# Rescheduling a four-layer GNN kernel: splitting edge weights one step at a time, earlier table parts, staggered W2 loads, and an earlier finish for the last node block

A Trainium2 kernel in raw Bass, reviewed for correctness before it was run.

## The reference

~~~python
import numpy as np
import jax
import jax.numpy as jnp
def _softmax(x, axis=-1):
    return jax.nn.softmax(x, axis=axis)
def _gelu(x):
    return jax.nn.gelu(x, approximate=True)
def _silu(x):
    return jax.nn.silu(x)
def _sigmoid(x):
    return jax.nn.sigmoid(x)
def _layernorm(x, axis=-1, eps=1e-05):
    m = jnp.mean(x, axis=axis, keepdims=True)
    v = jnp.var(x, axis=axis, keepdims=True)
    return (x - m) / jnp.sqrt(v + eps)
def _scatter_add(tgt, idx, src, axis=0):
    return tgt.at[idx].add(src)
def _segment_sum(src, seg, n):
    return jax.ops.segment_sum(src, seg, n)
kernel_name = 'mk_gnn_resnorm_d1_gnn_r8_422397'
def setup_inputs(seed: int=0):
    np.random.seed(seed)
    _w = jnp.asarray
    def _rec_inputs():
        import jax
        import jax.numpy as jnp
        _gk = jax.random.key(seed)
        x = -6.415e-05 + 1 * jax.random.normal(jax.random.fold_in(_gk, 1), (1250, 512), jnp.float32)
        src = jax.random.randint(jax.random.fold_in(_gk, 2), (40000,), 0, 1250, jnp.int32)
        dst = jax.random.randint(jax.random.fold_in(_gk, 3), (40000,), 0, 1250, jnp.int32)
        _o = jnp.argsort(dst, stable=True)
        src = src[_o]
        dst = dst[_o]
        edge_weight1 = -0.00598325 + 0.997157 * jax.random.normal(jax.random.fold_in(_gk, 12), (40000, 1), jnp.float32)
        return (x, src, dst, edge_weight1)
    x, src, dst, edge_weight1 = _rec_inputs()
    def _L0_gnn_setup():
        import jax, jax.numpy as jnp
        import numpy as np
        N, D, E, L = (2500, 512, 20000, 4)
        BN_EPS = 1e-05
        def _gine_layer(x, src, dst, edge_attr, eps, We, be, W1, b1, gamma, beta, W2, b2):
            e = edge_attr @ We + be
            m = jax.nn.relu(x[src] + e)
            agg = jax.ops.segment_sum(m, dst, num_segments=x.shape[0])
            h = ((1.0 + eps) * x + agg) @ W1 + b1
            mu = jnp.mean(h, axis=0)
            var = jnp.mean(jnp.square(h - mu), axis=0)
            h = (h - mu) * jax.lax.rsqrt(var + BN_EPS) * gamma + beta
            h = jax.nn.relu(h)
            return jax.nn.relu(h @ W2 + b2)
        key = jax.random.key(seed)
        ks = jax.random.split(key, 10)
        x = jax.random.normal(ks[0], (N, D), dtype=jnp.float32)
        edge_index = jax.random.randint(ks[1], (2, E), 0, N, dtype=jnp.int64)
        edge_attr = jax.random.normal(ks[2], (E, 1), dtype=jnp.float32)
        s1 = 1.0 / np.sqrt(D)
        params = {'eps': jnp.zeros((L,), jnp.float32), 'We': jax.random.normal(ks[3], (L, 1, D), jnp.float32) * 1.0, 'be': jnp.zeros((L, D), jnp.float32), 'W1': jax.random.normal(ks[4], (L, D, D), jnp.float32) * s1, 'b1': jnp.zeros((L, D), jnp.float32), 'gamma': jnp.ones((L, D), jnp.float32), 'beta': jnp.zeros((L, D), jnp.float32), 'W2': jax.random.normal(ks[5], (L, D, D), jnp.float32) * s1, 'b2': jnp.zeros((L, D), jnp.float32)}
        return {'x': x, 'edge_index': edge_index, 'edge_attr': edge_attr, **params}
    _L0_gnn_all = _L0_gnn_setup()
    _L0_gnn_in = {k: v for k, v in _L0_gnn_all.items() if k in ('eps', 'We', 'be', 'W1', 'b1', 'gamma', 'beta', 'W2', 'b2')}
    del _L0_gnn_all
    return {'x': x, 'src': src, 'dst': dst, 'edge_weight1': edge_weight1, 'L0_gnn_eps': _L0_gnn_in['eps'], 'L0_gnn_We': _L0_gnn_in['We'], 'L0_gnn_be': _L0_gnn_in['be'], 'L0_gnn_W1': _L0_gnn_in['W1'], 'L0_gnn_b1': _L0_gnn_in['b1'], 'L0_gnn_gamma': _L0_gnn_in['gamma'], 'L0_gnn_beta': _L0_gnn_in['beta'], 'L0_gnn_W2': _L0_gnn_in['W2'], 'L0_gnn_b2': _L0_gnn_in['b2']}
def reference(x, src, dst, edge_weight1, L0_gnn_eps, L0_gnn_We, L0_gnn_be, L0_gnn_W1, L0_gnn_b1, L0_gnn_gamma, L0_gnn_beta, L0_gnn_W2, L0_gnn_b2):
    import jax
    import jax.numpy as jnp
    def _L0_gnn_ref(x, edge_index, edge_attr, eps, We, be, W1, b1, gamma, beta, W2, b2):
        import jax, jax.numpy as jnp
        import numpy as np
        N, D, E, L = (2500, 512, 20000, 4)
        BN_EPS = 1e-05
        def _gine_layer(x, src, dst, edge_attr, eps, We, be, W1, b1, gamma, beta, W2, b2):
            e = edge_attr @ We + be
            m = jax.nn.relu(x[src] + e)
            agg = jax.ops.segment_sum(m, dst, num_segments=x.shape[0])
            h = ((1.0 + eps) * x + agg) @ W1 + b1
            mu = jnp.mean(h, axis=0)
            var = jnp.mean(jnp.square(h - mu), axis=0)
            h = (h - mu) * jax.lax.rsqrt(var + BN_EPS) * gamma + beta
            h = jax.nn.relu(h)
            return jax.nn.relu(h @ W2 + b2)
        src, dst = (edge_index[0], edge_index[1])
        for l in range(L):
            x = _gine_layer(x, src, dst, edge_attr, eps[l], We[l], be[l], W1[l], b1[l], gamma[l], beta[l], W2[l], b2[l])
        return x
    edge_index = jnp.stack([src, dst])
    x = _layernorm(x + _L0_gnn_ref(x, edge_index, edge_weight1, L0_gnn_eps, L0_gnn_We, L0_gnn_be, L0_gnn_W1, L0_gnn_b1, L0_gnn_gamma, L0_gnn_beta, L0_gnn_W2, L0_gnn_b2), axis=-1)
    return x
_drawn_inputs = setup_inputs
def setup_inputs(seed=0):
    import zlib
    import numpy as np
    out = dict(_drawn_inputs(seed))
    spreads = {'L0_gnn_eps': (0.0, 2.0),
     'L0_gnn_be': (0.0, 0.1),
     'L0_gnn_b1': (0.0, 2.0),
     'L0_gnn_gamma': (1.0, 0.2),
     'L0_gnn_beta': (0.0, 0.1),
     'L0_gnn_b2': (0.0, 0.1)}
    factors = {}
    for name, (base, spread) in spreads.items():
        noise = np.random.default_rng([zlib.crc32(name.encode()), seed]).standard_normal(out[name].shape)
        drawn = base * np.exp(spread * noise) if base else spread * noise
        out[name] = jnp.asarray(drawn.astype(out[name].dtype))
    for name, factor in factors.items():
        out[name] = (out[name] * factor).astype(out[name].dtype)
    return out
~~~

## The kernel before

This version passed the check below.

Parts that the change does not touch are left out, as marked.

~~~python
import itertools
import numpy as np
import concourse.bass as bass
from concourse import mybir
from contextlib import ExitStack
def gnn_layers(nc, x_pad, src_t, src_late, dst_t, w_t, We, be, W1, W2, b2, vectors, eps, out):
    fp32 = mybir.dt.float32
    bf16 = mybir.dt.bfloat16
    fp32r = mybir.dt.float32r
    i32 = mybir.dt.int32
    ALU = mybir.AluOpType
    ACT = mybir.ActivationFunctionType
    P = 128
    L, D, _ = W1.shape
    C = D // P
    N = out.shape[0]
    BLOCKS = x_pad.shape[0] // P
    T_PAD = src_t.shape[1]
    EDGES = 32 * N
    WIN, RUN, MARGIN = 32, 4, 16
    PAIR = 16
    WINDOWS = PAIR // RUN
    STEP = 2 * PAIR
    HALF = P // 2
    T = -(-EDGES // P)
    LAST = T - (BLOCKS - 1) * STEP
    assert T_PAD == BLOCKS * STEP and STEP * P == P * EDGES // N
    QUADS = STEP // 4
    EPS = 1e-05
    TAIL = N - (BLOCKS - 1) * P + MARGIN
    WARM = 4
    GAP = 3
    GUARD = 2 * P
    PLACED = HALF + 2 * MARGIN
    table = nc.dram_tensor("node_table", (N, D), fp32, kind="Internal").ap()
# ... lines 36 to 41 left out
    RUNS = list(range(0, PAIR, RUN))
    FULL = quads_of(0, RUNS, PAIR, [4] * 4) + quads_of(1, RUNS, PAIR, [4] * 4)
    PARTS = 2
    PRODUCTS = [(part, b) for part in range(PARTS) for b in range(BLOCKS)]
    SHORT = LAST - PAIR
    SHORT_RUNS = [-(-SHORT * g // WINDOWS) for g in range(WINDOWS)]
    FINAL = quads_of(0, RUNS, PAIR, [4] * 4) + quads_of(1, SHORT_RUNS, SHORT, [SHORT - 6, 3, 2, 1])
# ... lines 49 to 52 left out
    STEPS = [FULL] * (BLOCKS - 1) + [FINAL]
# ... lines 54 to 59 left out
    ON_PE = [[{STEPS[i][q][-1][1] for q in pe_quads(l, i)} for i in range(BLOCKS)] for l in range(L)]
    PE_TILES = [[(i, q) for i in range(BLOCKS) for q in pe_quads(l, i)] for l in range(L)]
    BY_TILE = sorted((STEPS[i][q][-1][1], i % 2, i, q) for i, q in PE_TILES[-1])
    COLUMNS = {(i, q): k for k, (_, _, i, q) in enumerate(BY_TILE)}
    assert all(place in COLUMNS for tiles in PE_TILES for place in tiles)
    PE_DONE = [sum(len(tiles) for tiles in PE_TILES[:l]) for l in range(L + 1)]
# ... lines 66 to 78 left out
    SHARES = [shares_of(l) for l in range(L)]
    FROM_X = 4
    LANDINGS = [[[16 * sum(tile not in ON_PE[l][i] for _, tile, _ in quad) for quad in STEPS[i]]
# ... lines 82 to 87 left out
    with ctx:
        def sb(name, shape, dt=fp32):
            return ctx.enter_context(nc.sbuf_tensor(name, shape, dt))
        def sem(name):
            return ctx.enter_context(nc.semaphore(name))
# ... lines 93 to 109 left out
        uT = sb("uT", [P, C, P])
        src_all = sb("src_all", [P, T_PAD], i32)
        def early(c, k, n=T_PAD):
            return hT[:, c, GUARD + k:GUARD + k + n]
        dst_all = early(0, C * P).bitcast(i32)
        w_all = early(1, C * P)
        rest = early(2, C * P)
        starts = early(3, C * P)
        src_rows = hT[0:len(COLUMNS), 0, GUARD:GUARD + P]
        w_parts = sb("w_parts", [P, T_PAD + STEP, 3], bf16)
        w_parts_cur = sb("w_parts_cur", [P, STEP, 3], bf16)
        def onehot_bf(h):
            late = hT[:, h, GUARD - MARGIN + (BLOCKS - 2) * P:GUARD - MARGIN + BLOCKS * P]
            return late.bitcast(bf16).rearrange("p (t n) -> p t n", n=WIN)
        negw_all = sb("negw_all", [P, T_PAD])
        row_all = sb("row_all", [P, T_PAD])
        local_all = sb("local_all", [P, T_PAD])
        cols = sb("cols", [P, P])
        part = sb("part", [P, 1])
# ... lines 129 to 162 left out
        def pb(name, shape):
            return ctx.enter_context(nc.psum_tensor(name, shape, fp32))
# ... lines 165 to 185 left out
        iotas = sem("iotas")
        cleared = sem("cleared")
        prep = sem("prep")
        row_ready = sem("row_ready")
        base_spread = sem("base_spread")
        place_ready = sem("place_ready")
        w_cols_ready = [sem(f"w_cols_ready{h}") for h in range(2)]
        w_onehot_ready = [sem(f"w_onehot_ready{h}") for h in range(2)]
        w_summed = [sem(f"w_summed{h}") for h in range(2)]
        negw_ready = sem("negw_ready")
        w_parts_ready = sem("w_parts_ready")
        w_copied = sem("w_copied")
        bad_counted = sem("bad_counted")
        bad_summed = sem("bad_summed")
        w_shifted = sem("w_shifted")
        w_placed = sem("w_placed")
        w_sum_ready = sem("w_sum_ready")
# ... lines 203 to 270 left out
        SLOW_SUMS = 8
# ... lines 272 to 276 left out
        WRITES = 16 * sum(len(real_rows(b)) for b in range(BLOCKS))
        PARAMS = 16 * 5
# ... lines 279 to 282 left out
        SPREADS = -(-len(COLUMNS) // C)
        ORDER = [BLOCKS - 1] + list(range(BLOCKS - 1))
        MORE_WRITES = WRITES + 16 * len(real_rows(ORDER[-1]))
        HALVES = [slice(0, D // 2), slice(D // 2, D)]
        def y_half(h):
            return y_ps[(BLOCKS - 1 + h) % 3][:, HALVES[h]]
        FEW = 2
        GROUPS = [slice(0, FEW), slice(FEW, C)]
        LAG = 4
        AHEAD = 3
        HR_ORDER = [(m, c) for g in GROUPS for m in range(AHEAD) for c in range(C)[g]]
        HR_ORDER += [(m, c) for m in range(AHEAD, BLOCKS) for c in range(C)]
        def hi_part(k):
            b = ORDER[k]
            nc.scalar.copy(table_parts[:, 0, b, :], table_stage(b)).then_inc(hi_ready, 1)
        def lo_part(engine, ops, k, n, ready):
            b = ORDER[k]
            engine.wait_ge(hi_ready, n + k + 1)
            ops.tensor_tensor(table_parts[:, 1, b, :], table_stage(b), table_parts[:, 0, b, :],
                              ALU.subtract).then_inc(ready, 1)
        x_order = [BLOCKS // 2 - 1] + list(range(BLOCKS // 2 - 1))
        block = ctx.enter_context(nc.Block())
        @block.sync
        def _(sp):
            sp.dma_start(src_all[:, :], src_t).then_inc(src_loaded, 16)
            sp.dma_start(dst_all[:, :], dst_t).then_inc(dst_loaded, 16)
            sp.dma_start(w_all[:, :], w_t).then_inc(w_loaded, 16)
            sp.dma_start(be_bc[:, :], be[0:1, :].to_broadcast([P, D])).then_inc(be_loaded, 16)
            sp.dma_start(We_bc[:, :], We[0:1, :].to_broadcast([P, D])).then_inc(We_loaded, 16)
            x_blocks = x_pad.rearrange("(b p) d -> p b d", p=P)
            for k in x_order:
                sp.dma_start(x_now[:, 2 * k:2 * k + 2, :], x_blocks[:, 2 * k:2 * k + 2, :]).then_inc(x_loaded[k], 16)
            def write_block(b, part=slice(0, D)):
                for a, z, n in real_rows(b):
                    sp.dma_start(table[n:n + z - a, part], rows[a:z, STEP // 2 + b, part]).then_inc(table_written, 16)
            for k, b in enumerate(ORDER):
                sp.wait_ge(staged, k + 1)
                write_block(b)
            for l in range(L):
                sp.wait_ge(params_free, 3 * l + 3)
                sp.dma_start(eps_cur[:, :], eps[l:l + 1, :].to_broadcast([P, 1])).then_inc(params_loaded, 16)
                sp.dma_start(vec[:, :, :], vectors[l:l + 1, :, :, :].rearrange("o p v c -> p (o v) c")).then_inc(params_loaded, 16)
                sp.dma_start(W1_sb[:, :, :], W1[l:l + 1, :, :].rearrange("o (c p) d -> p (o c) d", p=P)).then_inc(params_loaded, 16)
                sp.dma_start(b2_bc[:, :], b2[l:l + 1, :].to_broadcast([P, D])).then_inc(params_loaded, 16)
                sp.dma_start(be_bc[:, :], be[l + 1:l + 2, :].to_broadcast([P, D])).then_inc(params_loaded, 16)
                sp.wait_ge(quad_summed[7], BLOCKS * (l + 1))
                sp.dma_start(W2_sb, W2[l:l + 1, :, :].rearrange("o (c p) d -> p (o c) d", p=P)).then_inc(W2_loaded, 16)
                sp.wait_ge(bn_ready, 2 * l + 2)
                if l == L - 1:
                    for k in x_order:
                        sp.dma_start(x_now[:, 2 * k:2 * k + 2, :],
                                     x_blocks[:, 2 * k:2 * k + 2, :]).then_inc(x_reloaded[k], 16)
                    for k, b in enumerate(ORDER):
                        sp.wait_ge(ln_ready, k + 1)
                        for a, z, n in real_rows(b):
                            sp.dma_start(out[n:n + z - a, :], rows[a:z, b, :]).then_inc(out_written, 16)
                else:
                    sp.dma_start(We_bc[:, :], We[l + 1:l + 2, :].to_broadcast([P, D])).then_inc(We_loaded, 16)
                    for k, b in enumerate(ORDER[:-1]):
                        sp.wait_ge(staged, BLOCKS * (l + 1) + k + 1)
                        write_block(b)
                    sp.wait_ge(half_staged, l + 1)
                    write_block(ORDER[-1], HALVES[0])
                    sp.wait_ge(staged, BLOCKS * (l + 2))
                    write_block(ORDER[-1], HALVES[1])
            sp.wait_ge(table_written, WRITES + (L - 1) * MORE_WRITES)
            sp.wait_ge(out_written, WRITES)
        @block.gpsimd
        def _(pool):
# ... lines 352 to 360 left out
            def gather_quad(q, l, i, source, places):
                for slot, tile, _ in STEPS[i][q]:
# ... lines 363 to 365 left out
                    nc.gpsimd.indirect_dma_start(
                        rows[:, slot, :], None, source,
                        bass.IndirectOffsetOnAxis(places[:, t:t + 1], 0)).then_inc(landed[q], 16)
            pool.wait_ge(src_loaded, 16)
            pool.wait_ge(src_padded_ready, 1)
            for q in range(FROM_X):
                gather_quad(q, 0, 0, x_pad[:, :], src_padded)
            pool.wait_ge(flag_ready, 1)
            slow = pool.value_load(flag[0:1, 0:1], min_val=0, max_val=1)
            def layer_begins(l):
                pool.wait_ge(table_written, MORE_WRITES * l + WRITES)
                pool.wait_ge(x_updated, BLOCKS * l + 1)
            with pool.If(slow == 0):
                for l in range(L):
                    layer_begins(l)
                    for i in range(BLOCKS):
                        for q in range(FROM_X if l == 0 and i == 0 else 0, QUADS):
                            if i == 0 and q == QUADS // 2:
                                pool.wait_ge(lo_ready, BLOCKS * (l + 1))
                            pool.wait_ge(quad_summed[q], BLOCKS * l + i + 1)
                            gather_quad(q, l, i, table[:, :], src_all)
            with pool.Else():
                for q in range(FROM_X):
                    pool.wait_ge(landed[q], landed_count(q, 0, 0))
                for l in range(L):
                    layer_begins(l)
                    with pool.Fori(0, T) as t:
                        pool.wait_ge(slow_cols, T * l + t + 1)
                        pool.sem_inc(slow_waited, 1)
                        nc.gpsimd.indirect_dma_start(
                            rows[:, 0, :], None, table[:, :],
                            bass.IndirectOffsetOnAxis(src_one[:, 0:1], 0)).then_inc(slow_landed, 16)
                    pool.nop()
        @block.scalar
        def _(act):
            def move_parts(step, h):
                nc.scalar.copy(w_parts_cur[:, h * PAIR:(h + 1) * PAIR, :],
                               w_parts[:, STEP * step + h * PAIR:STEP * step + (h + 1) * PAIR, :]).then_inc(w_cols_ready[h], 1)
            def keep_consts():
                nc.scalar.copy(cols_ps, cols[:, 0:P])
                nc.scalar.copy(node_ps, node[:, :]).then_inc(consts_ready, 1)
            act.wait_ge(iotas, 1)
            keep_consts()
            act.wait_ge(be_loaded, 16)
            nc.scalar.copy(be_ps, be_bc[:, :])
            act.wait_ge(We_loaded, 16)
            nc.scalar.copy(We_ps[:, :], We_bc[:, :]).then_inc(We_ready, 1)
            act.wait_ge(src_turned, 1)
            nc.scalar.copy(src_rows, y_ps[1][0:len(COLUMNS), 0:P]).then_inc(src_rows_ready, 1)
            def keep_spread(m):
                act.wait_ge(src_spread, m + 1)
                k, z = C * m, min(C * m + C, len(COLUMNS))
# ... lines 418 to 423 left out
                    nc.scalar.mul(pair_w[:, h, :], w_ps[:, 3 * h:3 * h + 3], -1.0).then_inc(w_copied, 1)
            def next_w(b):
                act.wait_ge(w_copied, 2 * b)
                nc.scalar.copy(pair_w[:, 2, :], pair_w[:, 1, :]).then_inc(w_shifted, 1)
                act.wait_ge(w_shifted, b)
                copy_w(b)
            for m in range(3):
                keep_spread(m)
            for k in range(BLOCKS):
                act.wait_ge(staged, k + 1)
                hi_part(k)
                if k + 3 < SPREADS:
                    keep_spread(k + 3)
            for loaded in x_loaded:
                act.wait_ge(loaded, 16)
            def scale_u(n, i):
                act.wait_ge(block_summed, n + 1)
                nc.scalar.activation(u[:, :], x_now[:, i, :], ACT.Identity, scale=eps1[:, 0:1]).then_inc(u_scaled, 1)
            def slow_scale_u(n, i):
                act.wait_ge(block_summed, n + 1)
                nc.scalar.copy(w_sum_cur[:, :], w_sum[:, bass.ds(i, 1)])
                nc.scalar.activation(u[:, :], x_now[:, bass.ds(i, 1), :].rearrange("p o d -> p (o d)"),
                                     ACT.Identity, scale=eps1[:, 0:1]).then_inc(u_scaled, 1)
            def copy_pair(h, n, summed, value):
                act.wait_ge(block_summed, n + 1)
                act.wait_ge(summed, value)
                nc.scalar.copy(pair_sb[:, h, :], pair_ps[h][:, :]).then_inc(pair_copied[h], 1)
            def finish_block(n):
                act.wait_ge(block_summed, n + 2)
                act.wait_ge(h_summed, n + 1)
                nc.scalar.copy(uT[:, :, :], uT_ps[:, :, :]).then_inc(uT_copied, 1)
            def finish_h(n, i):
                act.wait_ge(h_summed, n + 2)
# ... lines 457 to 474 left out
            def edges(l):
                for i in range(BLOCKS):
                    n = BLOCKS * l + i
                    if 0 < i:
                        copy_pair(1, n - 1, quad_summed[7], n + 1)
                    if l == 0:
                        if 0 < i:
                            next_w(i)
                        else:
                            act.wait_ge(w_parts_ready, 1)
                            move_parts(0, 0)
                            move_parts(0, 1)
                            copy_w(0)
                        if i < BLOCKS - 1:
                            move_parts(i + 1, 0)
                            move_parts(i + 1, 1)
                    if 0 < i:
                        finish_block(n - 1)
                        nc.scalar.copy(carry[:, :], pair_sb[:, 1, :]).then_inc(carry_copied, 1)
                    scale_u(n, i)
                    copy_pair(0, n, quad_summed[3], n + 2)
                    if 0 < i:
                        finish_h(n - 1, i - 1)
# ... lines 498 to 501 left out
            def slow_edges(l):
                act.wait_ge(src_loaded, 16)
                act.wait_ge(negw_ready, 1)
                with act.Fori(0, T) as t:
                    act.wait_ge(slow_done, T * l + t + 1)
                    nc.scalar.copy(src_one[:, :], src_all[:, bass.ds(t, 1)])
                    nc.scalar.copy(row_one[:, :], row_all[:, bass.ds(t, 1)])
                    nc.scalar.copy(negw_one[:, :], negw_all[:, bass.ds(t, 1)]).then_inc(slow_cols, 1)
                with act.Fori(0, BLOCKS) as i:
                    n = BLOCKS * l + i
# ... lines 512 to 514 left out
            def dense(l):
# ... lines 516 to 534 left out
                def prepare_layer():
                    act.wait_ge(We_loaded, 16 * (l + 2))
                    nc.scalar.copy(We_ps[:, :], We_bc[:, :]).then_inc(We_ready, 1)
                relu_places = [0] + list(range(AHEAD, BLOCKS))
                if l == L - 1:
# ... lines 540 to 581 left out
        def _(dve):
            done = [0]
            def then_wait(ins):
                done[0] += 1
                ins.then_inc(prep, 1)
                dve.wait_ge(prep, done[0])
            nc.vector.memset(ones[:, :], 1.0)
            nc.vector.memset(eps_col[:, :], EPS)
            nc.vector.memset(pair_w[:, :, :], 0.0)
            nc.vector.memset(w_sum[:, :], 0.0)
            nc.vector.memset(w_parts[:, T_PAD:, :], 0.0)
            for s in w_summed + quad_summed + pair_copied + [carry_copied, block_summed, uT_copied, h_summed,
                                                             h_copied, slow_done, x_updated]:
                dve.sem_inc(s, 1)
            dve.wait_ge(src_loaded, 16)
            nc.vector.tensor_scalar(src_padded[:, :], src_all[:, 0:PAIR], float(MARGIN), None,
                                    ALU.add).then_inc(src_padded_ready, 1)
            dve.wait_ge(dst_loaded, 16)
            then_wait(nc.vector.tensor_scalar(row_all[:, :], dst_all[:, :], float(MARGIN), None, ALU.add))
            dve.sem_inc(row_ready, 1)
            dve.wait_ge(iotas, 1)
            then_wait(nc.vector.tensor_tensor(rest[:, :], row_all[:, :], starts[:, :], ALU.subtract))
            then_wait(nc.vector.tensor_scalar(local_all[:, :], rest[:, :], 0.0, None, ALU.is_lt))
            then_wait(nc.vector.scalar_tensor_tensor(rest[:, :], rest[:, :], float(PLACED - 1), local_all[:, :],
                                                     ALU.is_gt, ALU.add))
            dve.wait_ge(base_spread, 1)
# ... lines 608 to 616 left out
            for g, (a, z) in enumerate(zip(SHORT_RUNS, SHORT_RUNS[1:] + [T_PAD - whole])):
                last = local_of(whole + a, whole + z, z - a)
            then_wait(last)
            then_wait(nc.vector.scalar_tensor_tensor(rest[:, :], local_all[:, :], 0.0, rest[:, :], ALU.is_lt, ALU.add))
            nc.vector.scalar_tensor_tensor(rest[:, :], local_all[:, :], float(WIN - 1), rest[:, :],
                                           ALU.is_gt, ALU.add, accum_out=bad[:, :]).then_inc(bad_counted, 1)
# ... lines 623 to 643 left out
            dve.wait_ge(bad_summed, 1)
            then_wait(nc.vector.tensor_scalar(ok[:, :], pair_ps[1][:, 0:1], 0.0, None, ALU.is_equal))
            nc.vector.tensor_scalar(flag[:, :], ok[0:1, 0:1], 0.0, None, ALU.is_equal).then_inc(flag_ready, 1)
            nc.vector.tensor_scalar(mask_lo[:, :], node[:, :], 0.0, None, ALU.is_ge)
            windows = [slice(WIN * g, WIN * (g + 1)) for g in range(WINDOWS)]
            for g, at in enumerate(windows):
                last = nc.vector.tensor_scalar(place_in[at, :], part[at, :], float(-WIN * g), None, ALU.add)
            then_wait(last)
            nc.vector.scalar_tensor_tensor(mask[:, :], node[:, :], float(N), mask_lo[:, :], ALU.is_lt, ALU.mult)
            for g, at in enumerate(windows):
# ... lines 654 to 656 left out
                last = nc.vector.tensor_scalar(target[at, 2 * BLOCKS - 1:2 * BLOCKS], base_ps[at, first:first + 1],
                                               place_in[at, 0:1], None, ALU.add)
            then_wait(last)
            then_wait(nc.vector.tensor_tensor(target[:, :], target[:, :], starts[:, 0:T_PAD:PAIR], ALU.subtract))
            def w_onehots(b):
                for h in range(2):
                    dve.wait_ge(w_summed[h], b + 1)
                    make_onehot(onehot_bf(h), STEP * b + h * PAIR, PAIR).then_inc(w_onehot_ready[h], 1)
            def keep_w(b):
                dve.wait_ge(w_placed, b + 1)
                return nc.vector.tensor_reduce(w_sum[:, b:b + 1], w_sum_ps, mybir.AxisListType.X, ALU.add)
            dve.wait_ge(w_loaded, 16)
            then_wait(nc.vector.tensor_scalar(negw_all[:, :], w_all[:, :], -1.0, None, ALU.mult))
            dve.sem_inc(negw_ready, 1)
            dve.wait_ge(be_loaded, 16)
            for k, b in enumerate(ORDER):
                dve.wait_ge(x_loaded[b // 2], 16)
                nc.vector.tensor_tensor(table_stage(b), x_now[:, b, :], be_bc[:, :], ALU.add).then_inc(staged, 1)
            dve.wait_ge(staged, BLOCKS)
            dve.wait_ge(We_ready, 1)
            dve.sem_inc(params_free, 3)
            def first_parts():
                for k in range(BLOCKS):
                    lo_part(dve, nc.vector, k, 0, lo_ready)
            def split_w():
                left = negw_all
                for k in range(3):
                    then_wait(nc.vector.tensor_copy(w_parts[:, 0:T_PAD, k], left[:, :]))
                    if k < 2:
                        then_wait(nc.vector.tensor_tensor(rest[:, :], left[:, :], w_parts[:, 0:T_PAD, k], ALU.subtract))
                        left = rest
                dve.sem_inc(w_parts_ready, 1)
            def messages(q, l, i):
                dve.wait_ge(landed[q], landed_count(q, l, i))
                if l == 0 and i == 0 and q < FROM_X:
                    for slot, tile, _ in STEPS[i][q]:
                        if tile not in ON_PE[l][i]:
                            last = nc.vector.tensor_tensor(rows[:, slot, :], be_ps, rows[:, slot, :], ALU.add)
# ... lines 695 to 724 left out
            def bn_scales(l, g):
# ... lines 726 to 733 left out
                dve.wait_ge(bn_chain, 3 * (2 * l + g) + 3)
                nc.vector.tensor_tensor(bn_bias[:, f], vec[:, 2, f], bn_shift[:, f], ALU.subtract).then_inc(bn_ready, 1)
            def kept_stats(i):
                for c in range(C):
                    last = nc.vector.bn_stats(stats[:, c, i, :], hT[:, c, P * i:P * (i + 1)])
                return last
            def edge_step(l, i):
                n = BLOCKS * l + i
                for h in range(2):
                    dve.wait_ge(quad_summed[4 * h + 3], n + 1)
                    tiles = SHORT if i == BLOCKS - 1 and h == 1 else PAIR
                    make_onehot(onehot[:, h, 0:tiles, :], STEP * i + h * PAIR, tiles).then_inc(onehot_ready, 1)
                    for q in range(4 * h, 4 * h + 4):
                        messages(q, l, i)
                        if q in pe_quads(l, i):
                            k = PE_TILES[l].index((i, q)) + 2
                            if k < len(PE_TILES[l]):
                                make_src_onehot(l, k)
                        if q == 0 and l == 0 and i == 0:
                            first_parts()
                            split_w()
                            w_onehots(0)
                            make_place(0)
                        if q == 1 and l == 0 and i == 0:
                            dve.wait_ge(src_bc_ready, SPREADS)
                            make_src_onehot(l, 0)
                        if q == 2 and l == 0 and i == 0:
                            make_src_onehot(l, 1)
                        if q == 3 and l == 0:
                            keep_w(i).then_inc(w_sum_ready, 1)
                            dve.wait_ge(w_sum_ready, i + 1)
                        if q == 4 and i > 2:
                            dve.wait_ge(h_copied, n)
                            kept_stats(i - 1)
                        if q == 5 and i < BLOCKS - 1 and l == 0:
                            w_onehots(i + 1)
                        if q == (6 if i < BLOCKS - 1 else 4):
                            finish_u(n, w_sum[:, i:i + 1], u_ready)
                        if q == 6 and i < BLOCKS - 1:
                            dve.wait_ge(block_summed, n + 1)
                            make_place(i + 1)
                        if q == 7 and i == BLOCKS - 1:
                            dve.wait_ge(h_copied, n + 1)
                            kept_stats(i)
# ... lines 778 to 785 left out
            def edges(l):
# ... lines 787 to 792 left out
                for c in range(C):
# ... lines 794 to 797 left out
                    nc.vector.tensor_scalar(
                        hT[:, c, GUARD - MARGIN + (BLOCKS - 1) * P:GUARD - MARGIN + BLOCKS * P], last_h(c),
                        vec[:, 0, c:c + 1], None, ALU.add).then_inc(h_part_copied if c < C - 1 else h_copied, 1)
                    if c < C - 1:
                        dve.wait_ge(h_part_copied, (C - 1) * l + c + 1)
# ... lines 803 to 806 left out
                    nc.vector.bn_stats(stats[:, c, BLOCKS + 1, :],
                                       hT[:, c, GUARD - MARGIN + (BLOCKS - 1) * P:GUARD + N]).then_inc(stats_done, 1)
                    mean_and_variance(l, c)
                bn_scales(l, 1)
            def slow_edges(l):
                sums = rows[:, SLOW_SUMS:SLOW_SUMS + BLOCKS, :]
                dve.sem_inc(quad_summed[7], BLOCKS)
                if l == 0:
                    first_parts()
                    dve.wait_ge(src_bc_ready, SPREADS)
                    make_src_onehot(l, 0)
                dve.wait_ge(lo_ready, BLOCKS * (l + 1))
                for q in range(FROM_X):
                    dve.wait_ge(landed[q], landed_count(q, 0, 0))
                dve.wait_ge(table_written, MORE_WRITES * l + WRITES)
                nc.vector.memset(sums, 0.0).then_inc(slow_cleared, 1)
                dve.wait_ge(slow_cleared, l + 1)
                with dve.Fori(0, T) as t:
                    k0 = (2 + BLOCKS) * (T * l + t)
                    dve.wait_ge(slow_landed, 16 * (T * l + t + 1))
                    nc.vector.scalar_tensor_tensor(rows[:, 0, :], We_ps[:, :], negw_one[:, 0:1], rows[:, 0, :],
                                                   ALU.mult, ALU.max).then_inc(slow_chain, 1)
                    dve.wait_ge(slow_chain, k0 + 1)
                    nc.vector.scalar_tensor_tensor(rows[:, 1, :], We_ps[:, :], negw_one[:, 0:1], rows[:, 0, :],
                                                   ALU.mult, ALU.subtract).then_inc(slow_chain, 1)
                    for b in range(BLOCKS):
                        m = BLOCKS * (T * l + t) + b
# ... lines 834 to 837 left out
                        nc.vector.tensor_tensor(sums[:, b, :], sums[:, b, :], y_ps[0][:, :],
                                                ALU.subtract).then_inc(slow_chain, 1)
                    dve.wait_ge(slow_chain, k0 + 2 + BLOCKS)
                    dve.sem_inc(slow_done, 1)
# ... lines 842 to 857 left out
            def dense(l):
# ... lines 859 to 869 left out
                if l == L - 1:
                    def ln_second(k, b):
# ... lines 872 to 874 left out
                        nc.vector.tensor_scalar(y_stage(b), table_stage(b), ln_mv[:, b, 0:1], ln_rstd[:, b:b + 1],
                                                ALU.subtract, ALU.mult).then_inc(ln_ready, 1)
                    for k, b in enumerate(ORDER):
                        if k < BLOCKS - 1:
# ... lines 879 to 883 left out
                        nc.vector.scalar_tensor_tensor(table_stage(b), y_stage(b), 0.0, x_now[:, b, :],
                                                       ALU.max, ALU.add).then_inc(ln_chain, 1)
                        dve.wait_ge(ln_chain, 2 * k + 1)
                        nc.vector.bn_stats(ln_stats[:, b, :], table_stage(b)).then_inc(ln_chain, 1)
# ... lines 888 to 892 left out
                else:
                    for k, b in enumerate(ORDER):
                        if k < BLOCKS - 1:
                            add_b2(k, b)
                            nc.vector.scalar_tensor_tensor(table_stage(b), y_stage(b), 0.0, be_bc[:, :],
                                                           ALU.max, ALU.add).then_inc(staged, 1)
                        else:
                            for h, f in enumerate(HALVES):
                                add_b2_half(b, h)
                                nc.vector.scalar_tensor_tensor(
                                    table_stage(b)[:, f], y_stage(b)[:, f], 0.0, be_bc[:, f],
                                    ALU.max, ALU.add).then_inc(staged if h else half_staged, 1)
                        if k:
                            lo_part(dve, nc.vector, k - 1, BLOCKS * (l + 1), lo_ready)
# ... lines 907 to 920 left out
        def _(pe):
# ... lines 922 to 939 left out
            def sum_w(b):
                if b:
                    pe.wait_ge(w_sum_ready, b)
                    pe.wait_ge(w_copied, 2 * b)
                    pe.wait_ge(h_copied, b)
                for h in range(2):
                    pe.wait_ge(w_onehot_ready[h], b + 1)
                    pe.wait_ge(w_cols_ready[h], b + 1)
                    tiles, firsts, lasts = tiles_of(STEPS[b], h)
                    for t in tiles:
                        _, tile, win = t
                        j = tile - h * PAIR
                        last = nc.tensor.matmul(w_ps[WIN * win:WIN * (win + 1), 3 * h:3 * h + 3],
                                                onehot_bf(h)[:, j, :], w_parts_cur[:, tile, :],
                                                start=t in firsts, stop=t in lasts)
                    last.then_inc(w_summed[h], 1)
# ... lines 956 to 964 left out
            def sum_quad(q, l, i):
# ... lines 966 to 968 left out
                for t in quad:
                    slot, tile, win = t
                    last = nc.tensor.matmul(pair_ps[h][WIN * win:WIN * (win + 1), :],
                                            onehot[:, h, tile - h * PAIR, :], rows[:, slot, :],
                                            start=t in firsts, stop=t in lasts)
                last.then_inc(quad_summed[q], 1)
            def edge_step(l, i):
                n = BLOCKS * l + i
                final = i == BLOCKS - 1
                for q in range(QUADS):
# ... lines 979 to 982 left out
                    if 0 < i:
                        if q == 0:
                            open_block(n - 1, l, i - 1, True)
                            add_first_pair(n - 1, i - 1)
                        if q == (1 if final else 2):
                            close_block(n - 1, i - 1)
                        if q == 3:
                            product_h(n - 1, l, i - 1)
                    gather_share(l, QUADS * i + q)
                    if q == 0 and l == 0 and i == 0:
                        sum_w(0)
                    if q == 1 and l == 0:
                        place_w(i)
                    if q == 5 and final:
                        open_block(n, l, i, True)
                        add_first_pair(n, i)
                    if q == 6 and not final and l == 0:
                        sum_w(i + 1)
            def gather_share(l, place):
                k, products = SHARES[l].get(place, (0, []))
                if not products:
                    return
                if products[0] == PRODUCTS[0]:
                    pe.wait_ge(src_onehot_ready, PE_DONE[l] + k + 1)
                    if k == 0:
                        pe.wait_ge(lo_ready, BLOCKS * (l + 1))
                for part, b in products:
                    last = nc.tensor.matmul(y_ps[k % 2][:, :], src_onehot[:, k % 2, b, :], table_parts[:, part, b, :],
# ... lines 1011 to 1062 left out
            def edges(l):
                if l == 0:
                    pe.wait_ge(src_bc_ready, SPREADS)
                gather_share(l, -1)
                for i in range(BLOCKS):
# ... lines 1068 to 1077 left out
                                         start=True, stop=True).then_inc(slow_summed, 1)
                with pe.Fori(0, BLOCKS) as i:
                    open_block(BLOCKS * l + i, l, i, False)
                    product_h(BLOCKS * l + i, l)
            def dense(l):
                idle_products(uT_ps[:, :, :].rearrange("p c n -> p (c n)"), WARM)
                pe.wait_ge(W2_loaded, 16 * (l + 1))
                for k, (m, c) in enumerate(HR_ORDER[:-C]):
                    if m < 3 and c == 0:
                        if m + 1 < C - 1:
                            pe.wait_ge(h_part_copied, (C - 1) * l + m + 2)
                        else:
                            pe.wait_ge(h_copied, BLOCKS * (l + 1) + 1)
                    if m < AHEAD:
# ... lines 1092 to 1103 left out
                for h, f in enumerate(HALVES):
                    pe.wait_ge(y_added, BLOCKS * (l + 1) - 3 + h)
                    for c in range(C):
                        last = nc.tensor.matmul(y_half(h), hT[:, c, at:at + P], W2_sb[:, c, f],
                                                start=(c == 0), stop=(c == C - 1))
                    last.then_inc(y_summed if h else half_summed, 1)
                pe.wait_ge(y_summed, BLOCKS * (l + 1))
                pe.sem_inc(params_free, 1)
# ... lines 1112 to 1119 left out
def kernel(**inputs):
    import concourse.bacc as bacc
    from concourse.bass_utils import run_bass_kernel_spmd
    P, STEP, MARGIN = 128, 32, 16
    x = np.asarray(inputs["x"])
    N, D = x.shape
# ... lines 1126 to 1136 left out
    L = W1.shape[0]
# ... lines 1138 to 1152 left out
    args = [nc.dram_tensor(name, a.shape, mybir.dt.from_np(a.dtype), kind="ExternalInput").ap()
            for name, a in arrays.items()]
    out = nc.dram_tensor("out", (N, D), mybir.dt.float32, kind="ExternalOutput").ap()
# ... lines 1156 to 1159 left out
~~~

## The change

The change shortens the start of the first layer and the tail of every layer. The three-part bf16 split of the edge weights is now made one step at a time, straight into `w_parts_cur` on the Vector engine, so the large `w_parts` buffer and its copies go away. The low table parts are computed while the table is being staged, and the gathers wait only for the staged blocks whose slots they overwrite. W2 arrives in four pieces spread over the last step, and the last step's `finish_u`, `product_h` and `open_block` move to earlier quads so that the dense phase can start sooner.

~~~diff
--- before.py
+++ after.py
@@ -115,9 +115,9 @@
         w_all = early(1, C * P)
         rest = early(2, C * P)
         starts = early(3, C * P)
         src_rows = hT[0:len(COLUMNS), 0, GUARD:GUARD + P]
-        w_parts = sb("w_parts", [P, T_PAD + STEP, 3], bf16)
+        w_rest = sb("w_rest", [P, STEP])
         w_parts_cur = sb("w_parts_cur", [P, STEP, 3], bf16)
         def onehot_bf(h):
             late = hT[:, h, GUARD - MARGIN + (BLOCKS - 2) * P:GUARD - MARGIN + BLOCKS * P]
             return late.bitcast(bf16).rearrange("p (t n) -> p t n", n=WIN)
@@ -188,13 +188,11 @@
         prep = sem("prep")
         row_ready = sem("row_ready")
         base_spread = sem("base_spread")
         place_ready = sem("place_ready")
-        w_cols_ready = [sem(f"w_cols_ready{h}") for h in range(2)]
         w_onehot_ready = [sem(f"w_onehot_ready{h}") for h in range(2)]
         w_summed = [sem(f"w_summed{h}") for h in range(2)]
         negw_ready = sem("negw_ready")
-        w_parts_ready = sem("w_parts_ready")
         w_copied = sem("w_copied")
         bad_counted = sem("bad_counted")
         bad_summed = sem("bad_summed")
         w_shifted = sem("w_shifted")
@@ -325,9 +323,12 @@
                 sp.dma_start(W1_sb[:, :, :], W1[l:l + 1, :, :].rearrange("o (c p) d -> p (o c) d", p=P)).then_inc(params_loaded, 16)
                 sp.dma_start(b2_bc[:, :], b2[l:l + 1, :].to_broadcast([P, D])).then_inc(params_loaded, 16)
                 sp.dma_start(be_bc[:, :], be[l + 1:l + 2, :].to_broadcast([P, D])).then_inc(params_loaded, 16)
                 sp.wait_ge(quad_summed[7], BLOCKS * (l + 1))
-                sp.dma_start(W2_sb, W2[l:l + 1, :, :].rearrange("o (c p) d -> p (o c) d", p=P)).then_inc(W2_loaded, 16)
+                for c in range(C):
+                    if c:
+                        sp.wait_ge(quad_summed[c - 1], BLOCKS * (l + 1) + 1)
+                    sp.dma_start(W2_sb[:, c, :], W2[l, c * P:(c + 1) * P, :]).then_inc(W2_loaded, 16)
                 sp.wait_ge(bn_ready, 2 * l + 2)
                 if l == L - 1:
                     for k in x_order:
                         sp.dma_start(x_now[:, 2 * k:2 * k + 2, :],
@@ -374,15 +375,19 @@
             slow = pool.value_load(flag[0:1, 0:1], min_val=0, max_val=1)
             def layer_begins(l):
                 pool.wait_ge(table_written, MORE_WRITES * l + WRITES)
                 pool.wait_ge(x_updated, BLOCKS * l + 1)
+            staged_in = {}
+            for k, b in enumerate(ORDER):
+                staged_in[(STEP // 2 + b) // 4] = k + 1
+            staged_in = {q: max(n for p, n in staged_in.items() if p <= q) for q in staged_in}
             with pool.If(slow == 0):
                 for l in range(L):
                     layer_begins(l)
                     for i in range(BLOCKS):
                         for q in range(FROM_X if l == 0 and i == 0 else 0, QUADS):
-                            if i == 0 and q == QUADS // 2:
-                                pool.wait_ge(lo_ready, BLOCKS * (l + 1))
+                            if i == 0 and q in staged_in:
+                                pool.wait_ge(lo_ready, BLOCKS * l + staged_in[q])
                             pool.wait_ge(quad_summed[q], BLOCKS * l + i + 1)
                             gather_quad(q, l, i, table[:, :], src_all)
             with pool.Else():
                 for q in range(FROM_X):
@@ -397,11 +402,8 @@
                             bass.IndirectOffsetOnAxis(src_one[:, 0:1], 0)).then_inc(slow_landed, 16)
                     pool.nop()
         @block.scalar
         def _(act):
-            def move_parts(step, h):
-                nc.scalar.copy(w_parts_cur[:, h * PAIR:(h + 1) * PAIR, :],
-                               w_parts[:, STEP * step + h * PAIR:STEP * step + (h + 1) * PAIR, :]).then_inc(w_cols_ready[h], 1)
             def keep_consts():
                 nc.scalar.copy(cols_ps, cols[:, 0:P])
                 nc.scalar.copy(node_ps, node[:, :]).then_inc(consts_ready, 1)
             act.wait_ge(iotas, 1)
@@ -426,15 +428,14 @@
                 act.wait_ge(w_copied, 2 * b)
                 nc.scalar.copy(pair_w[:, 2, :], pair_w[:, 1, :]).then_inc(w_shifted, 1)
                 act.wait_ge(w_shifted, b)
                 copy_w(b)
-            for m in range(3):
-                keep_spread(m)
             for k in range(BLOCKS):
+                if k < SPREADS:
+                    keep_spread(k)
                 act.wait_ge(staged, k + 1)
                 hi_part(k)
-                if k + 3 < SPREADS:
-                    keep_spread(k + 3)
+            assert SPREADS <= BLOCKS
             for loaded in x_loaded:
                 act.wait_ge(loaded, 16)
             def scale_u(n, i):
                 act.wait_ge(block_summed, n + 1)
@@ -480,15 +481,9 @@
                     if l == 0:
                         if 0 < i:
                             next_w(i)
                         else:
-                            act.wait_ge(w_parts_ready, 1)
-                            move_parts(0, 0)
-                            move_parts(0, 1)
                             copy_w(0)
-                        if i < BLOCKS - 1:
-                            move_parts(i + 1, 0)
-                            move_parts(i + 1, 1)
                     if 0 < i:
                         finish_block(n - 1)
                         nc.scalar.copy(carry[:, :], pair_sb[:, 1, :]).then_inc(carry_copied, 1)
                     scale_u(n, i)
@@ -588,9 +583,8 @@
             nc.vector.memset(ones[:, :], 1.0)
             nc.vector.memset(eps_col[:, :], EPS)
             nc.vector.memset(pair_w[:, :, :], 0.0)
             nc.vector.memset(w_sum[:, :], 0.0)
-            nc.vector.memset(w_parts[:, T_PAD:, :], 0.0)
             for s in w_summed + quad_summed + pair_copied + [carry_copied, block_summed, uT_copied, h_summed,
                                                              h_copied, slow_done, x_updated]:
                 dve.sem_inc(s, 1)
             dve.wait_ge(src_loaded, 16)
@@ -660,8 +654,10 @@
             then_wait(nc.vector.tensor_tensor(target[:, :], target[:, :], starts[:, 0:T_PAD:PAIR], ALU.subtract))
             def w_onehots(b):
                 for h in range(2):
                     dve.wait_ge(w_summed[h], b + 1)
+                split_w(b)
+                for h in range(2):
                     make_onehot(onehot_bf(h), STEP * b + h * PAIR, PAIR).then_inc(w_onehot_ready[h], 1)
             def keep_w(b):
                 dve.wait_ge(w_placed, b + 1)
                 return nc.vector.tensor_reduce(w_sum[:, b:b + 1], w_sum_ps, mybir.AxisListType.X, ALU.add)
@@ -671,22 +667,22 @@
             dve.wait_ge(be_loaded, 16)
             for k, b in enumerate(ORDER):
                 dve.wait_ge(x_loaded[b // 2], 16)
                 nc.vector.tensor_tensor(table_stage(b), x_now[:, b, :], be_bc[:, :], ALU.add).then_inc(staged, 1)
+                if k > 1:
+                    lo_part(dve, nc.vector, k - 2, 0, lo_ready)
+            for k in (BLOCKS - 2, BLOCKS - 1):
+                lo_part(dve, nc.vector, k, 0, lo_ready)
             dve.wait_ge(staged, BLOCKS)
             dve.wait_ge(We_ready, 1)
             dve.sem_inc(params_free, 3)
-            def first_parts():
-                for k in range(BLOCKS):
-                    lo_part(dve, nc.vector, k, 0, lo_ready)
-            def split_w():
-                left = negw_all
+            def split_w(b):
+                left = negw_all[:, STEP * b:STEP * (b + 1)]
                 for k in range(3):
-                    then_wait(nc.vector.tensor_copy(w_parts[:, 0:T_PAD, k], left[:, :]))
+                    then_wait(nc.vector.tensor_copy(w_parts_cur[:, :, k], left))
                     if k < 2:
-                        then_wait(nc.vector.tensor_tensor(rest[:, :], left[:, :], w_parts[:, 0:T_PAD, k], ALU.subtract))
-                        left = rest
-                dve.sem_inc(w_parts_ready, 1)
+                        then_wait(nc.vector.tensor_tensor(w_rest[:, :], left, w_parts_cur[:, :, k], ALU.subtract))
+                        left = w_rest[:, :]
             def messages(q, l, i):
                 dve.wait_ge(landed[q], landed_count(q, l, i))
                 if l == 0 and i == 0 and q < FROM_X:
                     for slot, tile, _ in STEPS[i][q]:
@@ -749,10 +745,8 @@
                             k = PE_TILES[l].index((i, q)) + 2
                             if k < len(PE_TILES[l]):
                                 make_src_onehot(l, k)
                         if q == 0 and l == 0 and i == 0:
-                            first_parts()
-                            split_w()
                             w_onehots(0)
                             make_place(0)
                         if q == 1 and l == 0 and i == 0:
                             dve.wait_ge(src_bc_ready, SPREADS)
@@ -761,14 +755,14 @@
                             make_src_onehot(l, 1)
                         if q == 3 and l == 0:
                             keep_w(i).then_inc(w_sum_ready, 1)
                             dve.wait_ge(w_sum_ready, i + 1)
-                        if q == 4 and i > 2:
+                        if i > 2 and q == (4 if i < BLOCKS - 1 else 7):
                             dve.wait_ge(h_copied, n)
                             kept_stats(i - 1)
                         if q == 5 and i < BLOCKS - 1 and l == 0:
                             w_onehots(i + 1)
-                        if q == (6 if i < BLOCKS - 1 else 4):
+                        if q == (6 if i < BLOCKS - 1 else 2):
                             finish_u(n, w_sum[:, i:i + 1], u_ready)
                         if q == 6 and i < BLOCKS - 1:
                             dve.wait_ge(block_summed, n + 1)
                             make_place(i + 1)
@@ -809,11 +803,11 @@
                     mean_and_variance(l, c)
                 bn_scales(l, 1)
             def slow_edges(l):
                 sums = rows[:, SLOW_SUMS:SLOW_SUMS + BLOCKS, :]
-                dve.sem_inc(quad_summed[7], BLOCKS)
+                for q in (0, 1, 2, 7):
+                    dve.sem_inc(quad_summed[q], BLOCKS)
                 if l == 0:
-                    first_parts()
                     dve.wait_ge(src_bc_ready, SPREADS)
                     make_src_onehot(l, 0)
                 dve.wait_ge(lo_ready, BLOCKS * (l + 1))
                 for q in range(FROM_X):
@@ -943,9 +937,8 @@
                     pe.wait_ge(w_copied, 2 * b)
                     pe.wait_ge(h_copied, b)
                 for h in range(2):
                     pe.wait_ge(w_onehot_ready[h], b + 1)
-                    pe.wait_ge(w_cols_ready[h], b + 1)
                     tiles, firsts, lasts = tiles_of(STEPS[b], h)
                     for t in tiles:
                         _, tile, win = t
                         j = tile - h * PAIR
@@ -985,17 +978,18 @@
                             open_block(n - 1, l, i - 1, True)
                             add_first_pair(n - 1, i - 1)
                         if q == (1 if final else 2):
                             close_block(n - 1, i - 1)
-                        if q == 3:
+                        if q == (2 if final else 3):
                             product_h(n - 1, l, i - 1)
                     gather_share(l, QUADS * i + q)
                     if q == 0 and l == 0 and i == 0:
                         sum_w(0)
                     if q == 1 and l == 0:
                         place_w(i)
-                    if q == 5 and final:
+                    if q == 3 and final:
                         open_block(n, l, i, True)
+                    if q == 4 and final:
                         add_first_pair(n, i)
                     if q == 6 and not final and l == 0:
                         sum_w(i + 1)
             def gather_share(l, place):
@@ -1080,9 +1074,9 @@
                     open_block(BLOCKS * l + i, l, i, False)
                     product_h(BLOCKS * l + i, l)
             def dense(l):
                 idle_products(uT_ps[:, :, :].rearrange("p c n -> p (c n)"), WARM)
-                pe.wait_ge(W2_loaded, 16 * (l + 1))
+                pe.wait_ge(W2_loaded, 16 * C * (l + 1))
                 for k, (m, c) in enumerate(HR_ORDER[:-C]):
                     if m < 3 and c == 0:
                         if m + 1 < C - 1:
                             pe.wait_ge(h_part_copied, (C - 1) * l + m + 2)
~~~

## The check

The check is the build for the chip, then a run in the instruction-level simulator with its race detector on. The run must end, and the outputs must be finite and agree with the reference within bounds. The ways it can end:

A. it passes
B. a data race: two accesses to the same memory (SBUF, PSUM or DRAM) that nothing orders, a PSUM bank conflict among them
C. a semaphore race: a wait that different increments can meet, or an increment or clear that is not ordered with a wait and can change what the wait sees
D. deadlock or hang: instructions wait on each other for ever, whether the build finds the cycle, the simulator stops, or the run times out
E. NaN or inf turns up in an output or on the way
F. wrong values: finite, but they differ from the reference by more than the check allows
G. a read of memory that was never written or still holds another tile's data, or an access out of bounds
H. the build refuses the kernel: no space, an operand or instruction that the hardware rules do not allow, or a check of the builder such as low-precision accumulation
I. the chip stops the program with an error

## The review, before the run

The sizes are BLOCKS = 10, STEP = 32, QUADS = 8, C = 4, T = 313 and SHORT = 9.

**`w_sum` in the last step (least trusted).** `finish_u(n, w_sum[:, i:i+1], u_ready)` now runs at `q == (6 if i < BLOCKS - 1 else 2)`. Column `i` is written in layer 0 by `if q == 3 and l == 0: keep_w(i).then_inc(w_sum_ready, 1)`, which did not move.
- For i = 0..8 the write is at q 3 and the read at q 6, which is right.
- For i = 9 the read used to be at q 4, after the write. It is now at q 2, before it.
- Both are Vector instructions in one straight program, so no timing repairs the order. A wait inside `finish_u` for this value could not help, because the increment comes later on the same engine.
- `nc.vector.memset(w_sum[:, :], 0.0)` makes column 9 zero, so the read is initialised and finite.

Messages are formed as max(x + be, −w·We), so each node still needs (Σw)·We added. Block 9 (nodes 1136–1249, 114 of them) loses that term in layer 0.

With about 32 incoming edges of unit-variance weight, Σw has a spread near 5.7. The missing term is as large as the aggregate's own variation. It enters the batch statistics and is gathered by other nodes in layers 1–3. Layers 1–3 read the right column 9, since `keep_w(9)` has run by then, but their inputs are already wrong. This is far more than rounding.

A strict detector could report the read at q 2 and the later unwaited write by `keep_w` as a race. Both are on one in-order engine with the read first, so wrong values seem likelier. The existing `act.wait_ge(w_shifted, b)` guards a similar pattern, which keeps the race possible.

**`w_parts_cur`.** It is written by `split_w(b)` after both `dve.wait_ge(w_summed[h], b + 1)`. That count includes the initial 1, so `sum_w(b-1)` has finished reading. Every split instruction uses `then_wait`, and `w_onehot_ready` is raised afterwards, so dropping `w_cols_ready` is safe. `negw_all[:, 288:320]` lies inside T_PAD = 320.

**`w_rest`.** Only the Vector engine touches it, and every use is waited. It also removes the dependence on `rest`, which lives in `hT`.

**Gathers over staged slots.** `staged_in` becomes {4: 5, 5: 9, 6: 10}. ORDER is [9, 0, …, 8], so counts 5, 9 and 10 cover slots 16–19, 20–23 and 24–25. Each `lo_part` waits for its `hi_part`. `layer_begins` still waits for all table writes. This assumes quad q of a full step uses slots 4q..4q+3, and `quads_of` is not shown.

**`lo_part` during staging.** DVE waits for `hi_ready`, ACT waits for `staged`, and the lag of two blocks leaves no cycle between them. ACT now also places `hi_part(0)` before `keep_spread(1)`. If PE made many spreads before `bad_summed`, that could lock, and the PE setup is not visible. `assert SPREADS <= BLOCKS` needs at most 40 columns, also not visible.

**W2.** Four DMAs of 16 per layer meet `16 * C * (l + 1)`. `quad_summed[c-1] >= 10(l+1)+1` is reached when that quad of step 9 finishes, which needs nothing further from SP. The first wait on quad 7 still protects the slots. The slow branch adds 10 to semaphores 0, 1, 2 and 7, enough for these waits.

**Last-step PE order.** `close_block` at q 1 lets ACT run `scale_u`, and DVE's `finish_u` at q 2 then supplies `u_ready` for `open_block` at q 3. `product_h(n-1)` at q 2 precedes the next use of `uT_ps`. No cycle appears.

**Statistics.** `kept_stats(8)` moves to q 7, before `kept_stats(9)`. Its data was ready earlier, so this is safe.

Chances: A 5%, B 20%, C 1%, D 6%, E 1%, F 62%, G 1%, H 3%, I 1%.

Forecast: F

## The result

The version failed with a data race.

~~~text
RaceCondition: Single-core race (core 0)
WRITE(w_sum) without proper synchronization with prior op READ(w_sum) which is DVE instruction #558, but this WRITE is only synchronized with DVE instructions through #553.
Prior Instruction I-6760 : DVE TensorScalarPtr wait:S[u_scaled]>=10 out=[dt.float32@u_set:[[512, 128], [1, 512]]] in=[dt.float32@We_ps_set:[[512, 128], [1, 512]], dt.float32@w_sum_set+9:[[10, 128], [1, 1]], dt.float32@u_set:[[512, 128], [1, 512]]] op0=AluOpType.mult reverse0=False op1=AluOpType.add reverse1=False apply_transpose=False is_tensor_scalar_addr=False is_scalar_tensor_tensor=True is_tensor_tensor_scan=False negate_second_output=False  update:S[u_ready]++1
Current Instruction I-6767 : DVE TensorReduce wait:S[w_placed]>=10 out=[dt.float32@w_sum_set+9:[[10, 128], [1, 1]]] in=[dt.float32@h_ps_set+8:[[512, 128], [1, 3]]] op=AluOpType.add axis=AxisListType.X  update:S[w_sum_ready]++1
~~~

## The repair

A later version passed the same check. Against the failing version:

~~~diff
--- before.py
+++ after.py
@@ -747,19 +747,19 @@
                                 make_src_onehot(l, k)
                         if q == 0 and l == 0 and i == 0:
                             w_onehots(0)
                             make_place(0)
                         if q == 1 and l == 0 and i == 0:
                             dve.wait_ge(src_bc_ready, SPREADS)
                             make_src_onehot(l, 0)
                         if q == 2 and l == 0 and i == 0:
                             make_src_onehot(l, 1)
-                        if q == 3 and l == 0:
+                        if q == (3 if i < BLOCKS - 1 else 2) and l == 0:
                             keep_w(i).then_inc(w_sum_ready, 1)
                             dve.wait_ge(w_sum_ready, i + 1)
                         if i > 2 and q == (4 if i < BLOCKS - 1 else 7):
                             dve.wait_ge(h_copied, n)
                             kept_stats(i - 1)
                         if q == 5 and i < BLOCKS - 1 and l == 0:
                             w_onehots(i + 1)
                         if q == (6 if i < BLOCKS - 1 else 2):
                             finish_u(n, w_sum[:, i:i + 1], u_ready)
~~~

## Why

The change moves the last block's `finish_u` and leaves the write it depends on where it was. After the change, `if q == (6 if i < BLOCKS - 1 else 2):` guards `finish_u(n, w_sum[:, i:i + 1], u_ready)`. The writer keeps its old guard, `if q == 3 and l == 0:`, around `keep_w(i).then_inc(w_sum_ready, 1)`.

For blocks 0 to 8 the write comes at q 3 and the read at q 6. For block 9 in layer 0 the read comes at q 2 and the write at q 3. In the version before, block 9 read at q 4, after the write and its wait.

The tool's two instructions match this. The prior one is a `TensorScalarPtr` that reads `dt.float32@w_sum_set+9:[[10, 128], [1, 1]]`, waits on `S[u_scaled]>=10` and raises `u_ready`. It is the `finish_u` of layer 0, block 9. The current one is a `TensorReduce` that writes the same column, waits on `S[w_placed]>=10` and raises `w_sum_ready`. It is `keep_w(9)`, whose `dve.wait_ge(w_placed, b + 1)` gives 10 for b = 9.

Both run on the Vector engine, but the detector does not take the Vector engine's program order as proof that the earlier instruction has finished. It wants a wait that covers the read, which is DVE instruction #558, and finds the write ordered only through #553.

The read announces its end on `u_ready`. No line shown between the two has the Vector engine wait on anything that follows from it. `w_placed` does not appear to follow from it either. PE issues `place_w(i)` at q 1, while `open_block(n, l, i, True)`, the likely consumer of `u_ready`, comes at q 3 of the same step.

The report is a write after a read, yet the underlying error is the reversed order. Column 9 is cleared by `nc.vector.memset(w_sum[:, :], 0.0)`, and in layer 0 nothing else shown writes it before the read. The read would therefore see zero, and block 9 would lose its Σw·We term. That value error was not run as a separate failure; the race was what the check reported.

The repair changes one guard to `if q == (3 if i < BLOCKS - 1 else 2) and l == 0:`. In the q 2 trip of block 9, `keep_w` now stands above `finish_u` in the loop body. The existing `dve.wait_ge(w_sum_ready, i + 1)` stands between them, so the write has finished before the read starts. No later write to column 9 is shown that could collide with it.

The earlier wait can be met, because PE's `place_w(9)` is at q 1, and the version passed. This cures the order as well as the report. Adding only a wait between the read and the later write should remove the race message but would leave the read of zero (not run).

Every other part of the change is untouched by the repair and is in the version that passed: the per-step weight split, `staged_in`, the W2 pieces and the moved PE steps. The evidence does not settle which wait supplied the ordering through #553, nor how large the value error would have been.

## On a chip

Yes, by the code: the read stands before the only layer-0 write of column 9 shown, so in program order block 9 would use the zero from the memset and give wrong numbers (not run). Whether the missing wait between that read and the write does harm in itself is not shown; the VectorE page of the Trainium skill measures stale data for same-engine read-after-write, not for write-after-read.

## The review in hindsight

The review found the cause: `finish_u` for block 9 moved to q 2 while `keep_w` stayed at q 3. It worked out that the read meets the memset's zero. It then chose F instead of B.

The step that went wrong is "Both are on one in-order engine with the read first, so wrong values seem likelier." It took it as likelier that the detector accepts engine order for a write after a read. The kernel's own style speaks against that. `then_wait` puts a wait after Vector instructions that feed one another. In `next_w`, ACT copies out of `pair_w[:, 1, :]`, waits with `act.wait_ge(w_shifted, b)`, and only then lets `copy_w` overwrite `pair_w`. That is a guard for the same kind of hazard on one engine.

The review cited that guard, but used it only to keep the race possible. The check runs with its race detector on, and a race can be reported while the program is still running, whereas wrong outputs show only in a comparison with the reference.

## What to carry to other kernels

When a consumer is moved to an earlier trip for a special case such as the last block, check that its producer still comes before it, and compare the two guards for that trip. A read placed ahead of its write gets old data, and can also leave an unordered write after the read. Here the race detector did not count program order on the Vector engine as synchronisation, so look for a wait that covers the earlier instruction. Adding that wait alone can quieten the report while the order stays wrong.
